# A change to a kernel

A Trainium2 kernel in raw Bass. Each change is traced through the code before it is run; then its result is given, and at the end why.

## The inputs

The reference program's inputs, by name, type and shape:

~~~text
L0_attn_a_hidden_states: float32 [2, 512, 256]
L0_attn_a_x_proj_w: float32 [48, 256]
L0_attn_a_dt_proj_w: float32 [256, 16]
L0_attn_a_dt_proj_b: float32 [256]
L0_attn_a_A_log: float32 [256, 16]
L0_attn_a_D: float32 [256]
L0_attn_b_gamma: float32 [256]
L0_attn_b_Wq: float32 [256, 2048]
L0_attn_b_Wkv: float32 [256, 256]
L0_attn_b_Wo: float32 [2048, 256]
L0_ffn_gate_w: float32 [16, 256]
L0_ffn_Wg: float32 [16, 256, 128]
L0_ffn_Wu: float32 [16, 256, 128]
L0_ffn_Wd: float32 [16, 128, 256]
L0_ffn_sWg: float32 [256, 256]
L0_ffn_sWu: float32 [256, 256]
L0_ffn_sWd: float32 [256, 256]
L1_attn_a_Wq: float32 [2048, 256]
L1_attn_a_Wk: float32 [512, 256]
L1_attn_a_Wv: float32 [512, 256]
L1_attn_a_Wo: float32 [256, 2048]
L1_attn_b_wq: float32 [256, 2048]
L1_attn_b_wk: float32 [256, 2048]
L1_attn_b_wv: float32 [256, 2048]
L1_attn_b_wo: float32 [2048, 256]
L1_ffn_gate_w: float32 [64, 256]
L1_ffn_w_gate: float32 [64, 256, 176]
L1_ffn_w_up: float32 [64, 256, 176]
L1_ffn_w_down: float32 [64, 176, 256]
L1_ffn_sw_gate: float32 [256, 352]
L1_ffn_sw_up: float32 [256, 352]
L1_ffn_sw_down: float32 [352, 256]
~~~

## The kernel

This version passes the check below. Parts that the changes do not touch are left out, as marked.

~~~python
import math
import concourse.bass as bass
from concourse import mybir
F32 = mybir.dt.float32
BF16 = mybir.dt.bfloat16
F32R = mybir.dt.float32r
ALU = mybir.AluOpType
ACT = mybir.ActivationFunctionType
AX = mybir.AxisListType
P = 128
T, H = 1024, 256
SEQ = 512
NSEQ = T // SEQ
NT, NC = T // P, H // P
# ... lines 15 to 21 left out
NE1, TOP1, FF1 = 64, 6, 176
# ... lines 23 to 25 left out
NG1 = NE1 // GE
# ... lines 27 to 30 left out
        self.sem = nc.alloc_semaphore(f"{name}_{nc.next_id()}") if sem is None else sem
        self.prime = prime
class Area:
    def __init__(self, nc, low, high):
        self.nc, self.low, self.high = nc, low, high
    def take(self, name, shape, dtype, top=False):
# ... lines 37 to 39 left out
        if top:
# ... lines 41 to 46 left out
class Stage:
# ... lines 48 to 72 left out
    def joined(self, eng):
        if self.nr:
            eng.sem_inc(self.g.left[(self.nr - 1) % 2].sem, 1)
    def retire(self, pool):
        pool.wait_ge(self.g.left[self.nr % 2].sem, 5 * (self.nr // 2 + 1))
# ... lines 78 to 84 left out
def wait(eng, count, n, i=0, per=0):
    if isinstance(i, int):
# ... lines 87 to 92 left out
class Norm:
    TOTALS = {"stats": NT, "moments": NT, "rooted": NSEQ, "over": NSEQ, "normed": NT, "turned": NT * NC,
              "kept_first": NC, "kept_second": NC, "high": NC * NSEQ, "low": NC * NSEQ}
    def __init__(self, st, g, turn, after=None, gamma=None, again=False, xt=True, xt_first=True):
        self.g, self.turn, self.after, self.gamma, self.again = g, turn, after, gamma, again
# ... lines 98 to 122 left out
        g, c, cut = self.g, self.c, slice(s * NT // 2, (s + 1) * NT // 2)
# ... lines 124 to 129 left out
    def normalise(self, dve, s):
        g, c, cut = self.g, self.c, slice(s * NT // 2, (s + 1) * NT // 2)
        wait(dve, c["rooted"], s + 1)
        dve.reciprocal(g.rstd[:, cut], g.std[:, cut]).then_inc(c["over"].sem, 1)
        wait(dve, c["over"], s + 1)
        wait(dve, c["moments"], (s + 1) * NT // 2)
        for t in self.tiles(s):
            dve.tensor_scalar(g.xn[:, t, :], g.x[:, t, :], g.mv[:, t, 0:1], g.rstd[:, t:t + 1],
                              ALU.subtract, ALU.mult).then_inc(c["normed"].sem, 1)
    def turns(self, pe, s):
        g = self.g
        for c in range(NC):
            for t in self.tiles(s):
                wait(pe, self.c["normed"], t + 1)
                at = t % (NT // 2) * P
                pe.transpose(self.turn(s, c)[:, at:at + P], g.xn[:, t, c * P:(c + 1) * P], g.ident[:, :]) \
                    .then_inc(self.c["turned"].sem, 1)
    def keep(self, eng, s, c, on_vector=False):
# ... lines 148 to 153 left out
        else:
            op = eng.tensor_copy(dst, src) if gamma is None else eng.tensor_scalar(dst, src, gamma, None, ALU.mult)
# ... lines 156 to 162 left out
    def low(self, dve, s, c):
        g, cut = self.g, slice(s * SEQ, (s + 1) * SEQ)
        wait(dve, self.c["high"], s * NC + c + 1)
        src, high, dst = self.turn(s, c), g.xh[:, c, cut].bitcast(F32), g.xl[:, c, cut]
        op = dve.tensor_tensor(dst, src, high, ALU.subtract) if self.gamma is None else \
            dve.scalar_tensor_tensor(dst, src, self.gamma[:, c:c + 1], high, ALU.mult, ALU.subtract)
        op.then_inc(self.c["low"].sem, 1)
    def parts_scalar(self, act, s):
        for kept in (True, False) if self.xt_first else (False, True):
            for c in range(NC):
                if not kept:
                    self.high(act, s, c)
                elif self.xt:
                    if not self.xt_first:
                        wait(act, self.c["low"], s * NC + c + 1)
                    self.keep(act, s, c)
    def parts_vector(self, dve, s):
        for c in range(NC):
            self.low(dve, s, c)
def selective_scan(st, g, d):
    c = st.c = {n: st.count(n) for n in (
        "loaded", "projected", "rows", "split", "dt", "own", "size", "relu", "nega", "minus", "e", "lg", "over",
        "ready", "spread_b", "spread_c", "copied", "decay", "driven", "state", "read", "summed", "gated", "turned",
        "selected", "paced", "left")}
# ... lines 187 to 214 left out
    norm = Norm(st, g, lambda s, k: wide[:, k, s * SEQ:(s + 1) * SEQ], after=lambda t: (g.arrived[t // (NT // 2)], 16))
    st.after = lambda t: (c["left"], t // 2 + 1)
    st.turned_first, st.wide_last = False, True
# ... lines 218 to 228 left out
    def _(pool):
        pool.wait_ge(c["loaded"].sem, 64)
        pool.tensor_copy(pick[:, :, :], pick1[:, :].unsqueeze(2).broadcast_to([A3, HALF, P])) \
            .then_inc(c["selected"].sem, 1)
        def read(i, u):
# ... lines 234 to 236 left out
            for s in range(NSEQ):
                wait(pool, c["state"], 2 * u + s + 1, i, 4)
                pool.tensor_tensor(term[:, k, seq(s)], state[:, k, seq(s)], cs[:, k, seq(s)], ALU.mult) \
# ... lines 240 to 246 left out
    def _(pe):
        norm.turns(pe, 0)
        norm.turns(pe, 1)
# ... lines 250 to 265 left out
        def spread(i, u, n):
            for which in range(2):
# ... lines 268 to 271 left out
                for s in range(NSEQ):
                    row = 2 * i + (n + which * N_STATE)
                    at = slice(row, row + 1) if isinstance(i, int) else bass.ds(row, 1)
# ... lines 275 to 310 left out
    def _(act):
# ... lines 312 to 320 left out
        act.activation(nega[:, :, :], alog, ACT.Exp).then_inc(c["nega"].sem, 1)
        for dc in range(NC):
# ... lines 323 to 328 left out
            act.activation(e[:, dc, :], size[:, dc, :], ACT.Exp, scale=-1.0).then_inc(c["e"].sem, 1)
# ... lines 330 to 332 left out
            act.activation(size[:, dc, :], lg[:, dc, :], ACT.Exp, scale=-1.0).then_inc(c["over"].sem, 1)
        act.wait_ge(c["minus"].sem, 1)
        def decays(i, dc, n):
            u = dc * N_STATE + n
            at = slice(n, n + 1) if isinstance(i, int) else bass.ds(2 * i + n, 1)
            for s in range(NSEQ):
                wait(act, c["state"], 2 * u - 1 + s, i, 4)
                act.sem_inc(c["paced"].sem, 1)
                act.activation(decay[:, seq(s)], delta[:, dc, seq(s)], ACT.Exp, scale=nega[:, dc, at]) \
# ... lines 342 to 353 left out
    def _(dve):
# ... lines 355 to 363 left out
        def link(op):
            n[0] += 1
            op.then_inc(c["own"].sem, 1)
            dve.wait_ge(c["own"].sem, n[0])
        dve.wait_ge(c["rows"].sem, 2)
        link(dve.tensor_copy(part[:, :], rows[0:A3, :]))
        dve.tensor_copy(stack[0:HALF, :], part[0:HALF, :])
        link(dve.tensor_tensor(rest[:, :], rows[0:A3, :], part[:, :], ALU.subtract))
        link(dve.tensor_copy(part[:, :], rest[:, :]))
        dve.tensor_copy(stack[HALF:2 * HALF, :], part[HALF:2 * HALF, :])
        link(dve.tensor_tensor(rest[:, :], rest[:, :], part[:, :], ALU.subtract))
        dve.tensor_copy(stack[2 * HALF:A3, :], rest[2 * HALF:A3, :]).then_inc(c["split"].sem, 1)
        dve.wait_ge(c["nega"].sem, 1)
        dve.tensor_scalar(nega[:, :, :], nega[:, :, :], -1.0, None, ALU.mult).then_inc(c["minus"].sem, 1)
        for dc in range(NC):
            dve.wait_ge(c["e"].sem, dc + 1)
            link(dve.tensor_scalar(lost[:, dc, :], e[:, dc, :], 1.0, 1.0, ALU.add, ALU.subtract))
            link(dve.tensor_tensor(lost[:, dc, :], e[:, dc, :], lost[:, dc, :], ALU.subtract))
            dve.wait_ge(c["over"].sem, dc + 1)
            link(dve.tensor_tensor(lost[:, dc, :], lost[:, dc, :], size[:, dc, :], ALU.mult))
            link(dve.tensor_tensor(lost[:, dc, :], lost[:, dc, :], lg[:, dc, :], ALU.add))
            link(dve.tensor_tensor(delta[:, dc, :], relu[:, dc, :], lost[:, dc, :], ALU.add))
            dve.tensor_tensor(du[:, dc, :], delta[:, dc, :], g.xt[:, dc, :], ALU.mult).then_inc(c["ready"].sem, 1)
        dve.wait_ge(c["ready"].sem, NC)
        def scan(i, dc, n):
# ... lines 389 to 391 left out
            dve.tensor_tensor(drive[:, k, :], du[:, dc, :], wide[:, 0, :], ALU.mult).then_inc(c["driven"].sem, 1)
            wait(dve, c["driven"], u + 1, i, 2)
            for s in range(NSEQ):
                wait(dve, c["read"], 2 * u - 3 + s, i, 4)
                wait(dve, c["decay"], 2 * u + s + 1, i, 4)
                dve.tensor_tensor_scan(state[:, k, seq(s)], decay[:, seq(s)], drive[:, k, seq(s)], 0.0,
                                       ALU.mult, ALU.add).then_inc(c["state"].sem, 1)
        def gate(dc):
            wait(dve, c["summed"], (dc + 1) * N_STATE)
            for s in range(NSEQ):
                dve.scalar_tensor_tensor(mixed[:, dc, seq(s)], g.xt[:, dc, seq(s)], dvec[:, dc:dc + 1],
                                         acc[:, seq(s)], ALU.mult, ALU.add).then_inc(c["gated"].sem, 1)
# ... lines 404 to 412 left out
        for t in range(0, NT, 2):
            dve.wait_ge(c["turned"].sem, NT + t + 2)
            x2 = g.x[:, t:t + 2, :].rearrange("p a h -> p (a h)")
            dve.tensor_tensor(x2, x2, wide[:, t // 4, (t % 4) * H:(t % 4 + 2) * H], ALU.add) \
                .then_inc(c["left"].sem, 1)
            if t == NT // 2 - 2:
                st.next.norm.stats(dve, 0)
def mixture(st, g, d, free, prior):
# ... lines 421 to 439 left out
    score = z4.take("score", [P, NT, NE0], F32, top=True)
    left = z4.take("left", [P, NT, NE0], F32, top=True)
    top = z4.take("top", [P, NT, 8], F32, top=True)
    total = z4.take("total", [P, NT], F32, top=True)
    weight = z4.take("weight", [P, NT, NU0], F32, top=True)
# ... lines 445 to 452 left out
    st.after = after
    st.nearly = (c["added"], 2 * (UNITS - 1))
    st.turned_first, st.wide_last = True, False
    norm = st.norm = Norm(st, g, lambda s, k: g.banks[:, (6 if s else 4) + k, :], after=prior.after)
# ... lines 457 to 465 left out
    def _(pe):
        def logits(s):
# ... lines 468 to 471 left out
            elif prior.wide_last:
                wait(pe, *prior.after(NT - 1))
# ... lines 474 to 502 left out
        if not prior.turned_first:
            norm.turns(pe, 0)
# ... lines 505 to 507 left out
        for u in range(UNITS):
            if u == TURN:
                wait(pe, c["added"], 2 * (TURN - 1))
                norm.turns(pe, 1)
            if u == TURN + 1:
                logits(1)
            if u == NU0 + TURN:
                wait(pe, c["added"], 2 * (u - 1))
                st.next.norm.turns(pe, 0)
            if u == 0:
                wait(pe, *prior.after(NT - 1))
# ... lines 519 to 534 left out
    def _(act):
        def split(n):
            wait(act, full[n % 4], 16 * (n // 4 + 1))
            if n == 2:
                wait(act, *prior.after(NT - 1))
                st.joined(act)
            act.activation(w_high(n), raw[:, n % 4, :], ACT.Copy).then_inc(c["w_high"].sem, 1)
        def gates(s):
            act.wait_ge(c["logits"].sem, s + 1)
            act.activation(score[:, s * HALF:(s + 1) * HALF, :].rearrange("p t e -> p (t e)"),
                           g.banks[:, 6 - 2 * s, 0:HALF * NE0], ACT.Sigmoid).then_inc(c["gates"].sem, 1)
        if not prior.turned_first:
            norm.root(act, 0)
        split(0)
        if not prior.turned_first:
            norm.parts_scalar(act, 0)
        split(1)
        if prior.turned_first:
            act.preload_act_table(ACT.Sqrt)
        norm.root(act, 1)
        act.preload_act_table(ACT.Sigmoid)
        gates(0)
        act.preload_act_table(ACT.Silu)
        for u in range(UNITS):
# ... lines 559 to 562 left out
            act.activation(silu[:, u % 2, :], g.banks[:, 2 * (u % 2), :], ACT.Silu).then_inc(c["silu"].sem, 1)
# ... lines 564 to 566 left out
            if u == TURN:
                norm.parts_scalar(act, 1)
            if u == TURN + 1:
                gates(1)
                act.preload_act_table(ACT.Silu)
            if u == NU0 + 1:
                st.next.norm.root(act, 0)
                act.preload_act_table(ACT.Silu)
            if u == NU0 + TURN:
                st.next.norm.parts_scalar(act, 0)
    @st.gpsimd
    def _(pool):
        st.joined(pool)
        for n in range(NU0):
            wait(pool, c["w_high"], n + 1)
            pool.tensor_tensor(w_low(n), raw[:, n % 4, :], w_high(n).bitcast(F32), ALU.subtract) \
                .then_inc(c["w_low"].sem, 1)
    @st.vector
    def _(dve):
        own = [0]
        def link(op):
            own[0] += 1
            op.then_inc(c["own"].sem, 1)
            dve.wait_ge(c["own"].sem, own[0])
        def route(s):
            cut = slice(s * HALF, (s + 1) * HALF)
            dve.wait_ge(c["gates"].sem, s + 1)
            for t in norm.tiles(s):
                op = dve.max(top[:, t, :], score[:, t, :])
            link(op)
            for t in norm.tiles(s):
                op = dve.match_replace(left[:, t, :], top[:, t, :], score[:, t, :], -1.0)
            link(op)
            link(dve.scalar_tensor_tensor(left[:, cut, :], left[:, cut, :], 0.0, score[:, cut, :], ALU.is_lt, ALU.mult))
            link(dve.reduce_sum(total[:, cut], left[:, cut, :], axis=AX.X))
            link(dve.tensor_scalar(total[:, cut], total[:, cut], 1e-6, None, ALU.add))
            link(dve.reciprocal(total[:, cut], total[:, cut]))
            link(dve.tensor_scalar(total[:, cut], total[:, cut], ROUTED_SCALE, None, ALU.mult))
            link(dve.tensor_tensor(weight[:, cut, 0:NE0], left[:, cut, :],
                                   total[:, cut].unsqueeze(2).broadcast_to([P, HALF, NE0]), ALU.mult))
        def product(u):
            wait(dve, c["silu"], u + 1)
            wait(dve, c["low"], u - 1)
            dve.tensor_tensor(inner[:, u % 2, :], silu[:, u % 2, :], g.banks[:, 2 * (u % 2) + 1, :], ALU.mult) \
                .then_inc(c["prod"].sem, 1)
        def inner_low(u):
            wait(dve, c["high"], u + 1)
            dve.tensor_tensor(inner_lo[:, u % 2, :], inner[:, u % 2, :], inner_hi[:, u % 2, :].bitcast(F32),
                              ALU.subtract).then_inc(c["low"].sem, 1)
        def add(u):
            s, n = u // NU0, u % NU0
            wait(dve, c["down"], u + 1)
            for t in range(HALF):
# ... lines 620 to 622 left out
                last = dve.scalar_tensor_tensor(x, outs(u)[:, t, :], weight[:, s * HALF + t, n:n + 1], x,
                                                ALU.mult, ALU.add)
                if t % 2 == 1:
                    last.then_inc(c["added"].sem, 1)
        if not prior.turned_first:
            norm.normalise(dve, 0)
        norm.stats(dve, 1)
        if not prior.turned_first:
            norm.parts_vector(dve, 0)
# ... lines 632 to 637 left out
        for u in range(1, UNITS):
# ... lines 639 to 641 left out
            if u == TURN:
                norm.parts_vector(dve, 1)
# ... lines 644 to 649 left out
            if u == NU0 + TURN:
                st.next.norm.parts_vector(dve, 0)
        add(UNITS - 1)
def attention(st, g, d, prior, name, kv_every, window, gamma=None, again=False):
# ... lines 654 to 658 left out
    NQ = SEQ // P
# ... lines 660 to 682 left out
    c = st.c = {n: st.count(n, p) for n, p in (
        ("loaded", 0), ("wo_even", 0), ("wo_odd", 0), ("wo_high", 0), ("wo_low", 2), ("o_high", 0), ("o_low", 0),
        ("o_used", 0), ("wq_even", 0), ("wq_odd", 0), ("kv_even", 0), ("kv_odd", 0), ("ready", 0), ("turns", 0),
# ... lines 686 to 688 left out
        ("vproj", 4), ("vkept", 4), ("scores", 8), ("peak", 0), ("expd", 8), ("recip", 0), ("normed", 0), ("normed_v", 0),
        ("turned", 8), ("pt_v", 8), ("pt_a", 8), ("values", 6), ("okept", 4), ("left", 0))}
# ... lines 691 to 703 left out
    wk_lo = (z3 if PAIRED else z4).take("wk_lo", [P, KVSLOTS, NC, P], F32R, top=PAIRED)
# ... lines 705 to 710 left out
    if PAIRED:
        wv_hi = z3.take("wv_hi", [P, NC, 2 * P], F32R, top=PAIRED)
        wv_lo = z3.take("wv_lo", [P, NC, 2 * P], F32R, top=PAIRED)
    prob = z3.take("prob", [P, NSEQ, WIDTH], F32)
    pt = z3.take("pt", [P, NSEQ, NQ, PTW], F32)
    peak = z4.take("peak", [P, NSEQ, NQ], F32)
    sums = z4.take("sums", [P, NSEQ, NQ], F32)
# ... lines 718 to 721 left out
    norm = st.norm = Norm(st, g, lambda s, k: banks[:, (0 if s else 6) + k, :], after=prior.after, gamma=gamma, again=again,
                          xt=not PAIRED, xt_first=False)
    st.after = lambda t: (c["left"], t // 2 + 1)
    st.turned_first, st.wide_last = True, False
# ... lines 726 to 728 left out
    def cosed_at(i, m, r):
        if isinstance(i, int) and i * BODY + m == 0:
# ... lines 731 to 742 left out
    def value_steps(i, n):
        if not PAIRED:
            return []
        if n % 4 == 3 and (not isinstance(i, int) or i * BODY + n + 1 < UNITS):
# ... lines 747 to 749 left out
    def _(sp):
        def load(i, h):
            at = bass.ds(i * U + h, 1) if not isinstance(i, int) else slice(i * U + h, i * U + h + 1)
# ... lines 753 to 781 left out
    def _(pe):
# ... lines 783 to 828 left out
        def score(i, m, gi):
# ... lines 830 to 833 left out
            wait(pe, c["expd"], NG * (m - 1) + gi + 1, i, NG * BODY)
# ... lines 835 to 863 left out
        def sum_values(i, n):
# ... lines 865 to 873 left out
            if not VBANK:
                m = min(n + 2, UNITS - i * BODY) if isinstance(i, int) else n + 2
# ... lines 876 to 884 left out
            last.then_inc(c["values"].sem, 1)
        def out_half(u):
            t, half = u // 2, u % 2
            wait(pe, c["wo_low"], HEADS)
            wait(pe, c["o_low"], u + 1)
            to = banks[:, t // 2, (t % 2) * H:(t % 2 + 1) * H]
            for h in range(WO):
                o_hi, o_lo = high_head(u, h), o_low_half(u)[:, h, :]
                hi, lo = (w[:, half * WO + h, :] for w in (wo_hi, wo_lo))
                pe.matmul(to, o_hi, hi, start=(half == h == 0), stop=False)
                pe.matmul(to, o_hi, lo, start=False, stop=False)
                last = pe.matmul(to, o_lo, hi, start=False, stop=(half == 1 and h == WO - 1))
            last.then_inc(c["o_used"].sem, 1)
        def slot(i, n):
            static = isinstance(i, int)
# ... lines 900 to 906 stand in the diff
            if static and i == LOOPS and n == BODY - 1:
                wait(pe, c["expd"], NG * UNITS)
                out_half(0)
            for gi in range(NG):
                if live(n + 1):
                    score(i, n + 1, gi)
                if live(n):
                    turn(i, n, gi)
            for q in value_steps(i, n)[:1]:
                value_step(i, q)
            if live(n + 3):
                rope_unit(i, n + 3, 0)
                if kv(n + 3):
                    rope_unit(i, n + 3, 1)
            if live(n):
                sum_values(i, n)
            if static and i == LOOPS and n == BODY - 1:
                out_half(1)
            for q in value_steps(i, n)[1:]:
                value_step(i, q)
            if not PAIRED and live(n + 2) and kv(n + 2) and not (static and i == 0 and n == -2):
                value_unit(i, n + 2)
        if not prior.turned_first:
            norm.turns(pe, 0)
        norm.wait_parts(pe, 0)
        wait(pe, *prior.nearly)
# ... lines 933 to 938 stand in the diff
        for n in range(-2, 0):
            slot(0, n)
        with pe.Fori(0, LOOPS) as i:
            for n in range(BODY):
                slot(i, n)
        for n in range(BODY):
            slot(LOOPS, n)
        for u in range(2, 2 * NT):
            if u == 13:
                st.next.norm.turns(pe, 0)
            out_half(u)
    def o_half(u):
        return o[:, (u % 2) * WO:(u % 2 + 1) * WO, u // 2 * P:(u // 2 + 1) * P]
    def o_low_half(u):
        return o_low[:, (u % 2) * WO:(u % 2 + 1) * WO, u // 2 * P:(u // 2 + 1) * P]
# ... lines 954 to 965 left out
    def head_at(i, h):
        return bass.ds(i * U + h, 1) if not isinstance(i, int) else slice(i * U + h, i * U + h + 1)
# ... lines 968 to 988 left out
    def _(act):
        for n in ("swapped", "part_high", "expd", "pt_a", "okept", "vkept", "wq_high", "wk_high", "wv_high"):
# ... lines 991 to 1005 left out
        def swap_halves(i, m, which):
            r = before(m, "rope") + which
            wait(act, c["proj"], r + 1, i, per_rope)
            wait(act, c["rotated"], r - 1, i, per_rope)
            act.activation(swap[0:P // 2, r % 2, :], p_bank[r % 2][P // 2:P, :], ACT.Copy)
            act.activation(swap[P // 2:P, r % 2, :], p_bank[r % 2][0:P // 2, :], ACT.Copy) \
                .then_inc(c["swapped"].sem, 1)
# ... lines 1013 to 1029 left out
        def exps(i, m, gi):
            s = m % NSEQ
            wait(act, c["peak"], NG * m + gi + 1, i, NG * BODY)
            wait(act, c["turned"], NG * (m - 2) + gi + 1, i, NG * BODY)
            for t in groups[gi]:
                n = len(keys[t]) * P
                last = act.activation(prob[:, s, cols[t]:cols[t] + n], s_bank[gi][:, psum_col[t]:psum_col[t] + n],
                                      ACT.Exp, bias=peak[:, s, t:t + 1], accum_out=sums[:, s, t:t + 1])
            last.then_inc(c["expd"].sem, 1)
        def slot(i, n):
            static = isinstance(i, int)
# ... lines 1041 to 1057 left out
            if live(n + 3):
                swap_halves(i, n + 3, 0)
                if kv(n + 3):
                    swap_halves(i, n + 3, 1)
# ... lines 1062 to 1074 left out
                act.activation(v[:, m % NSEQ].rearrange("p t n -> p (t n)"), v_bank, ACT.Copy) \
                    .then_inc(c["vkept"].sem, 1)
        def o_high(u):
            wait(act, c["proj"], before(BODY, "rope") + LOOPS * per_rope)
            wait(act, c["okept"], UNITS // 2 + 1 if u == 0 else UNITS - 1 if u < NT else UNITS)
            wait(act, c["o_used"], u - 1)
            act.activation(high_half(u), o_half(u).rearrange("p (a h) n -> p a h n", a=2), ACT.Copy) \
                .then_inc(c["o_high"].sem, 1)
        if not prior.turned_first:
            norm.root(act, 0)
        st.joined(act)
        weights_high(0, 0)
        if not prior.turned_first:
            norm.parts_scalar(act, 0)
        if prior.turned_first:
# ... lines 1090 to 1102 stand in the diff
            for n in range(BODY):
                slot(i, n)
        for n in range(BODY):
            slot(LOOPS, n)
            if n in (BODY - 3, BODY - 2):
                o_high(n - (BODY - 3))
        for u in range(2, 2 * NT):
            o_high(u)
            if u == 11:
                st.next.norm.root(act, 0)
            if u == 14:
                st.next.norm.parts_scalar(act, 0)
    @st.vector
    def _(dve):
        if not prior.turned_first:
            norm.normalise(dve, 0)
        norm.stats(dve, 1)
        if not prior.turned_first:
            norm.parts_vector(dve, 0)
        st.joined(dve)
        dve.wait_ge(c["loaded"].sem, 48)
        dve.tensor_scalar(mask[:, :, :], mask1[:, :, :], NEG, None, ALU.mult) \
# ... lines 1125 to 1127 left out
        def peaks(i, m, gi):
            s = m % NSEQ
            wait(dve, c["scores"], NG * m + gi + 1, i, NG * BODY)
            wait(dve, c["expd"], NG * (m - 2) + gi + 1, i, NG * BODY)
            for t in groups[gi]:
                last = dve.reduce_max(peak[:, s, t:t + 1],
                                      s_bank[gi][:, psum_col[t]:psum_col[t] + len(keys[t]) * P],
                                      axis=AX.X, negate=True)
            last.then_inc(c["peak"].sem, 1)
        def recips(i, m, gi):
            s = m % NSEQ
            wait(dve, c["expd"], NG * m + gi + 1, i, NG * BODY)
            cut = slice(groups[gi][0], groups[gi][-1] + 1)
            dve.reciprocal(recip[:, s, cut], sums[:, s, cut]).then_inc(c["recip"].sem, 1)
        def rope_low(i, m, which):
# ... lines 1143 to 1146 left out
            dve.tensor_tensor(lo[:, s, :], cosed_at(i, m, r), hi[:, s, :].bitcast(F32), ALU.subtract) \
                .then_inc(c["part_low"].sem, 1)
        def rotate(i, m, which):
# ... lines 1150 to 1152 left out
            dve.tensor_tensor(cosed_at(i, m, r), p_bank[r % 2], ropes[:, which, 0, :], ALU.mult) \
                .then_inc(c["cosed"].sem, 1)
            dve.tensor_tensor(swap[:, r % 2, :], swap[:, r % 2, :], ropes[:, which, 1, :], ALU.mult) \
                .then_inc(c["sined"].sem, 1)
        def slot(i, n):
            static = isinstance(i, int)
# ... lines 1159 to 1167 left out
            if live(n + 1):
# ... lines 1169 to 1171 left out
                for t in groups[-1]:
                    row = prob[:, s, cols[t]:cols[t] + len(keys[t]) * P]
                    last = dve.tensor_scalar(row, row, recip[:, s, t:t + 1], None, ALU.mult)
# ... lines 1175 to 1180 left out
                rotate(i, n + 3, 0)
                if kv(n + 3):
                    rotate(i, n + 3, 1)
            if n % NSEQ == 0 and live(n + 4):
                out_low(i, n + 4)
        def out_low(i, m):
            h = m // NSEQ
            wait(dve, c["wo_high"], h + 1, i, U)
            dve.tensor_tensor(wo_lo[:, head_at(i, h), :], wo[:, h % 2:h % 2 + 1, :],
                              wo_hi[:, head_at(i, h), :].bitcast(F32), ALU.subtract).then_inc(c["wo_low"].sem, 1)
        def o_low(u):
            wait(dve, c["o_high"], u + 1)
            half = o_half(u).rearrange("p (a h) n -> p a h n", a=2)
            to = o_low_half(u).rearrange("p (a h) n -> p a h n", a=2)
            dve.tensor_tensor(to, half, high_half(u).bitcast(F32), ALU.subtract).then_inc(c["o_low"].sem, 1)
# ... lines 1196 to 1203 stand in the diff
            for n in range(BODY):
                slot(i, n)
        for n in range(BODY):
            slot(LOOPS, n)
            if n in (BODY - 3, BODY - 2):
                o_low(n - (BODY - 3))
        def add_out(pair):
            dve.wait_ge(c["o_used"].sem, 4 * (pair + 1))
            x2 = g.x[:, 2 * pair:2 * pair + 2, :].rearrange("p a h -> p (a h)")
            dve.tensor_tensor(x2, x2, banks[:, pair, :], ALU.add).then_inc(c["left"].sem, 1)
        for u in range(2, 2 * NT):
            o_low(u)
            if u >= 5 and u % 4 == 1:
                add_out(u // 4 - 1)
            if u == 9:
# ... lines 1219 to 1221 left out
            if u == 15:
                st.next.norm.parts_vector(dve, 0)
        add_out(NT // 2 - 1)
    @st.gpsimd
    def _(pool):
        for n in ("rotated", "wq_low", "wk_low", "wv_low"):
            pool.sem_inc(c[n].sem, c[n].prime)
        def weights_low(i, m):
            h = m // NSEQ
            wait(pool, c["wq_high"], h + 1, i, U)
            pool.tensor_tensor(wq_lo[:, h % 2], wq[:, h % 2], wq_hi[:, h % 2].bitcast(F32), ALU.subtract) \
                .then_inc(c["wq_low"].sem, 1)
            if has_kv(m) and (kv_every < HEADS or m == 0):
# ... lines 1235 to 1237 left out
                pool.tensor_tensor(wk_lo[:, k], wkv[:, k, 0], wk_hi[:, k].bitcast(F32), ALU.subtract) \
                    .then_inc(c["wk_low"].sem, 1)
        def norms(i, m, gi):
            s = m % NSEQ
            wait(pool, c["recip"], NG * m + gi + 1, i, NG * BODY)
            pool.sem_inc(c["turns"].sem, 1)
            for t in groups[gi]:
                part = prob[:, s, cols[t]:cols[t] + len(keys[t]) * P]
                last = pool.tensor_scalar(part, part, recip[:, s, t:t + 1], None, ALU.mult)
            last.then_inc(c["normed"].sem, 1)
        def value_weights_low(i, h):
# ... lines 1249 to 1251 left out
            pool.tensor_tensor(wv_lo[:, :, cut], wkv[:, k, 1], wv_hi[:, :, cut].bitcast(F32), ALU.subtract) \
# ... lines 1253 to 1259 left out
        def slot(i, n):
            static = isinstance(i, int)
# ... lines 1262 to 1268 left out
            if PAIRED and n % 4 in (1, 2) and live(n + 4 - n % 4):
                value_weights_low(i, (n + 4) // 2 if n % 4 == 2 else (n + 3) // 2)
            if live(n + 3):
                rotated(i, n + 3, 0)
                if kv(n + 3):
                    rotated(i, n + 3, 1)
        st.joined(pool)
        weights_low(0, 0)
        for n in range(-3, 0):
            slot(0, n)
        with pool.Fori(0, LOOPS) as i:
            for n in range(BODY):
                slot(i, n)
        for n in range(BODY):
            slot(LOOPS, n)
def capacity_mixture(st, g, d, prior, free, opened, out=None):
# ... lines 1285 to 1291 stand in the diff
        ("kept0", 4), ("kept1", 4), ("inner", 4), ("silu", 4), ("acted", 4), ("turned", 4), ("moved", 4),
        ("down", 4), ("split", 4), ("summed", 4), ("chain", 0), ("parted", 0), ("added", 0), ("stored", 0))}
    gu_full, d_full = ([c[f"{w}_{n}"] for n in ("first", "second", "third", "fourth")] for w in ("gu", "d"))
    SENTINEL, FLOOR = 3e38, -3e38
    HT = NT // NSEQ
    BODY = 4
    HALF = BODY // 2
    LOOPS = NG1 // BODY - 1
    z1, z2, z3, z4 = st.areas()
    wgu, wd = [], []
    for area in (z3, z3, z1, z1):
        wgu.append(area.take("wgu", [P, GE, NC, 2 * FF1], F32))
        wd.append(area.take("wd", [HF1, GE, 2, H], F32))
    router = z3.take("router", [P, NC, NE1], F32)
    ranks1 = z3.take("ranks", [P, 2 * P], F32)
    ranks = z3.take("ranks_b", [P, 2 * P], BF16)
    slot1 = z3.take("slot1", [P, CAP], F32)
    own = z3.take("own", [P, GE * 3], F32)
    peak = z3.take("peak", [P, NT], F32)
    sums = z3.take("sums", [P, NT], F32)
    wtmp = z3.take("wtmp", [P, 2, GE * 3], F32)
    wslot = z3.take("wslot", [P, 2], F32)
    top = z3.take("top", [P, NT, 8], F32)
    maskb = z3.take("maskb", [P, NT, NE1], BF16)
    ahead = z3.take("ahead", [P, NT, NE1], BF16)
    score = z1.take("score", [P, NT, NE1 + 2], F32)
    left = z1.take("left", [P, NT, NE1 + 2], F32)
    place = z1.take("place", [P, NT, NE1], F32)
    wrest = z1.take("wrest", [P, NT, NE1], F32)
    wpart = z1.take("wpart", [P, NT, NE1], BF16)
    wparts = z1.take("wparts", [P, NT, NE1, 3], BF16)
# ... lines 1323 to 1350 left out
    norm = st.norm = Norm(st, g, lambda s, k: banks[:, (2 if s else 0) + k, :], after=prior.after)
    st.after = lambda t: (c["added"], t // 2 + 1)
    st.nearly = (c["added"], 1)
    st.turned_first, st.wide_last = False, False
    wparts_g = wparts[:, :, :, :].rearrange("p t (n e) c -> p t n (e c)", e=GE)
    b_sh = g.banks[:, 0:4, :]
    @st.sync
    def _(sp):
# ... lines 1359 to 1364 left out
        def load(i, k):
            at = bass.ds(BODY * i + k, 1) if not isinstance(i, int) else slice(BODY * i + k, BODY * i + k + 1)
# ... lines 1367 to 1369 left out
            if isinstance(i, int):
# ... lines 1371 to 1386 left out
    def live(i, m):
        return not isinstance(i, int) or 0 <= i * BODY + m < NG1
    @st.tensor
    def _(pe):
        for n in ("inner", "down", "gathered", "weighed", "spread0", "spread1", "turned", "summed"):
            pe.sem_inc(c[n].sem, c[n].prime)
        def logits(s):
            norm.wait_xt(pe, s)
            for t in norm.tiles(s):
                for kc in range(NC):
                    last = pe.matmul(banks[:, s, t % HT * NE1:(t % HT + 1) * NE1], g.xt[:, kc, t * P:(t + 1) * P],
                                     router[:, kc, :], start=(kc == 0), stop=(kc == NC - 1))
            last.then_inc(c["logits"].sem, 1)
        def count_places():
            pe.wait_ge(c["masked"].sem, 1)
            for t in range(NT):
                pe.matmul(banks[:, 2, t * NE1:(t + 1) * NE1], ranks[:, 0:P], maskb[:, t, :], start=True, stop=False)
                last = pe.matmul(banks[:, 2, t * NE1:(t + 1) * NE1], ranks[:, P:], ahead[:, t, :],
# ... lines 1405 to 1421 left out
        pe.wait_ge(c["sw_low"].sem, 1)
        shared(0)
        wait(pe, *prior.after(NT - 1))
        st.joined(pe)
        norm.turns(pe, 1)
# ... lines 1427 to 1435 left out
        pe.wait_ge(c["sw_low"].sem, 2)
# ... lines 1437 to 1443 left out
                pe.matmul(acc[:, t, :], shin_hi[:, j, cut], shd_lo[:, j, :], start=False, stop=True,
                          skip_group_check=True)
                pe.matmul(acc[:, t, :], shin_lo[:, j, cut], shd_hi[:, j, :], start=False, stop=True,
                          skip_group_check=True)
        pe.wait_ge(c["parted"].sem, 1)
        def gather(i, q):
            wait(pe, c["paired"], 2 * q + 2, i, BODY)
            wait(pe, c["buffered"], q, i, HALF)
            for hc in range(NC):
                for t in range(NT):
                    for part in (x_hi, x_lo):
                        last = pe.matmul(b_gather[:, hc * 2 * P:(hc + 1) * 2 * P], part[:, t, hc * P:(hc + 1) * P],
                                         pair[:, t, :], start=(t == 0 and part is x_hi),
                                         stop=(t == NT - 1 and part is x_lo))
            last.then_inc(c["gathered"].sem, 1)
# ... lines 1459 to 1464 stand in the diff
                                 start=(t == 0), stop=(t == NT - 1))
            last.then_inc(c["weighed"].sem, 1)
        def spread(i, m, half):
            k = m % 2
            if half == 0:
                wait(pe, c["picked"], m + 1, i, BODY)
            wait(pe, c["kept1" if half == 0 else "kept0"], m + half, i, BODY)
            for j in range(4):
                t = 4 * half + j
                last = pe.matmul(b_spread[:, j * P:(j + 1) * P], pick[:, k, t, :], g.identb[:, :],
                                 start=True, stop=True)
            last.then_inc(c[f"spread{half}"].sem, 1)
        def inner(i, n):
            k = n % 2
            wait(pe, gu_full[n % BODY], 16 * (n // BODY) + 16, i, 16)
# ... lines 1480 to 1503 left out
        def sum_up(i, n):
# ... lines 1505 to 1508 left out
            for t in range(NT):
# ... lines 1510 to 1512 left out
                if isinstance(i, int) and i == LOOPS and n == BODY - 1 and t == NT // 2 - 1:
# ... lines 1514 to 1540 left out
    def _(act):
        for n in ("buffered", "silu", "moved", "kept1"):
            act.sem_inc(c[n].sem, c[n].prime)
        def shared_silu(n):
            act.wait_ge(c["sinner"].sem, n + 1)
            wait(act, c["sprod"], n - 1)
            act.activation(shsilu[:, n % 2, :], b_sh[:, (n % 2) * 2, :], ACT.Silu).then_inc(c["ssilu"].sem, 1)
        def shared_high(n):
            s, j = n // NSH, n % NSH
            act.wait_ge(c["sprod"].sem, n + 1)
            act.activation(shin_hi[:, j, s * SEQ:(s + 1) * SEQ], shinner[:, n % 2, :], ACT.Copy) \
                .then_inc(c["shigh"].sem, 1)
        st.joined(act)
        norm.root(act, 1)
        shared_silu(0)
        norm.parts_scalar(act, 1)
# ... lines 1557 to 1570 stand in the diff
                wait(act, c["acted"], n, i, BODY)
                act.activation(silu[:, :], b_inner[:, 0:FF1], ACT.Silu).then_inc(c["silu"].sem, 1)
            if n % 2 == 1 and live(i, n + 1):
                q = (n + 1) // 2
                wait(act, c["gathered"], q + 1, i, HALF)
                wait(act, c["inner"], n + 1, i, BODY)
                act.activation(buf[:, :, :].rearrange("p c s -> p (c s)"), b_gather, ACT.Copy) \
                    .then_inc(c["buffered"].sem, 1)
            if live(i, n):
                wait(act, c["turned"], n + 1, i, BODY)
                wait(act, c["down"], n, i, BODY)
                act.activation(actt[:, :, :].rearrange("p c s -> p (c s)"), b_turn, ACT.Copy) \
                    .then_inc(c["moved"].sem, 1)
                m = n + BODY - 1
                if live(i, m) and (not isinstance(i, int) or i * BODY + m >= BODY):
                    at = bass.ds(BODY * i + m, 1) if not isinstance(i, int) else slice(BODY * i + m, BODY * i + m + 1)
# ... lines 1587 to 1601 left out
        if st.next:
            act.preload_act_table(ACT.Sqrt)
    @st.gpsimd
    def _(pool):
        st.joined(pool)
        pool.wait_ge(c["shared_w"].sem, 32)
        for n, (w, hi, lo) in enumerate(((shgu, shgu_hi, shgu_lo), (shd, shd_hi, shd_lo))):
            w, hi, lo = (a[tuple([slice(None)] * len(a.shape))] for a in (w, hi, lo))
            pool.tensor_copy(hi, w).then_inc(c["sw_high"].sem, 1)
            pool.wait_ge(c["sw_high"].sem, n + 1)
            pool.tensor_tensor(lo, w, hi.bitcast(F32), ALU.subtract).then_inc(c["sw_low"].sem, 1)
        for n in range(NSH * NSEQ):
# ... lines 1614 to 1616 left out
            pool.tensor_tensor(shin_lo[:, j, cut], shinner[:, n % 2, :], shin_hi[:, j, cut].bitcast(F32),
                               ALU.subtract).then_inc(c["slow"].sem, 1)
    @st.vector
    def _(dve):
# ... lines 1621 to 1623 left out
        def link(op):
            done[0] += 1
            op.then_inc(c["own_v"].sem, 1)
            dve.wait_ge(c["own_v"].sem, done[0])
        norm.stats(dve, 1)
        st.joined(dve)
        def shared_product(n):
            dve.wait_ge(c["ssilu"].sem, n + 1)
            wait(dve, c["slow"], n - 1)
            dve.tensor_tensor(shinner[:, n % 2, :], shsilu[:, n % 2, :],
                              b_sh[:, (n % 2) * 2 + 1, :], ALU.mult).then_inc(c["sprod"].sem, 1)
        dve.memset(score[:, :, NE1:], SENTINEL)
        dve.memset(ahead[:, 0, :], 0.0)
        dve.wait_ge(c["loaded"].sem, 64)
        dve.tensor_copy(ranks[:, :], ranks1[:, :])
        def choose(s):
            cut, bank = slice(s * HT, (s + 1) * HT), banks[:, s, 0:HT * NE1].rearrange("p (t e) -> p t e", e=NE1)
            dve.wait_ge(c["logits"].sem, s + 1)
            link(dve.tensor_copy(score[:, cut, 0:NE1], bank))
# ... lines 1643 to 1652 stand in the diff
            link(op)
            link(dve.tensor_scalar(maskb[:, cut, :], left[:, cut, 0:NE1], FLOOR / 2, None, ALU.is_lt))
        def count_ahead(first, beyond):
            for t in range(first, beyond):
                op = dve.tensor_tensor(ahead[:, t, :], ahead[:, t - 1, :], maskb[:, t - 1, :], ALU.add)
                if t < NT - 1:
                    link(op)
            if beyond == NT:
                op.then_inc(c["masked"].sem, 1)
        norm.normalise(dve, 1)
        norm.wait_xn(dve)
        shared_product(0)
        choose(0)
        norm.parts_vector(dve, 1)
        count_ahead(1, HT + 1)
# ... lines 1668 to 1688 stand in the diff
            link(dve.tensor_tensor(wrest[:, :, :], wrest[:, :, :], wpart[:, :, :], ALU.subtract))
# ... lines 1690 to 1696 stand in the diff
                .then_inc(c["xrest"].sem, 1)
            dve.wait_ge(c["xrest"].sem, 1)
            dve.sem_inc(c["parted"].sem, 1)
        def picks(i, m):
            wait(dve, c["spread1"], m - 1, i, BODY)
            at = bass.ds((BODY * i + m) * GE, GE) if not isinstance(i, int) \
                else slice((BODY * i + m) * GE, (BODY * i + m + 1) * GE)
            dve.tensor_tensor(pick[:, m % 2].rearrange("p t (e s) -> p t e s", s=CAP),
                              place[:, :, at].unsqueeze(3).broadcast_to([P, NT, GE, CAP]),
                              slot1[:, :].unsqueeze(1).unsqueeze(1).broadcast_to([P, NT, GE, CAP]),
                              ALU.is_equal).then_inc(c["picked"].sem, 1)
        def pairs(i, q, half):
            if half == 0:
                wait(dve, c["gathered"], q, i, HALF)
            at = bass.ds((BODY * i + 2 * q) * GE, 2 * GE) if not isinstance(i, int) \
                else slice((BODY * i + 2 * q) * GE, (BODY * i + 2 * q + 2) * GE)
            cut = slice(half * NT // 2, (half + 1) * NT // 2)
            dve.tensor_tensor(pair[:, cut, :].rearrange("p t (e s) -> p t e s", s=CAP),
                              place[:, cut, at].unsqueeze(3).broadcast_to([P, NT // 2, 2 * GE, CAP]),
                              slot1[:, :].unsqueeze(1).unsqueeze(1)
                              .broadcast_to([P, NT // 2, 2 * GE, CAP]), ALU.is_equal).then_inc(c["paired"].sem, 1)
        def slot(i, n):
            if n % 2 == 0 and live(i, n + 2):
                pairs(i, (n + 2) // 2, 0)
            if live(i, n):
                wait(dve, c["silu"], n + 1, i, BODY)
                wait(dve, c["turned"], n, i, BODY)
                dve.tensor_tensor(acted[:, :], silu[:, :], b_inner[:, FF1:2 * FF1], ALU.mult) \
                    .then_inc(c["acted"].sem, 1)
            if live(i, n + 1):
# ... lines 1727 to 1732 left out
                dve.tensor_tensor_reduce(out=wtmp[:, m % 2, :], in0=b_weight, in1=own[:, :], scale=1.0, scalar=0.0,
                                         op0=ALU.mult, op1=ALU.add, accum_out=wslot[:, m % 2:m % 2 + 1]) \
                    .then_inc(c["sloted"].sem, 1)
            if live(i, n + 2):
                picks(i, n + 2)
            if live(i, n):
                k = n % 2
                wait(dve, c["down"], n + 1, i, BODY)
                wait(dve, c["sloted"], n + 1, i, BODY)
                wait(dve, c["summed"], n - 1, i, BODY)
                dve.tensor_scalar(y[:, :], b_out, wslot[:, k:k + 1], None, ALU.mult).then_inc(c["chain"].sem, 1)
                dve.tensor_scalar(yparts[:, k, 0, :], b_out, wslot[:, k:k + 1], None, ALU.mult) \
                    .then_inc(c["chain"].sem, 1)
                wait(dve, c["chain"], 2 * n + 2, i, 2 * BODY)
                dve.tensor_tensor(yparts[:, k, 1, :], y[:, :], yparts[:, k, 0, :].bitcast(F32), ALU.subtract) \
# ... lines 1748 to 1758 stand in the diff
        with dve.Fori(1, LOOPS) as i:
            for n in range(BODY):
                slot(i, n)
        for n in range(BODY):
            slot(LOOPS, n)
        for t in range(0, NT, 2):
            wait(dve, c["summed"], NG1 + t // (NT // 2))
            x2 = g.x[:, t:t + 2, :].rearrange("p a h -> p (a h)")
            dve.tensor_tensor(x2, x2, acc[:, t:t + 2, :].rearrange("p a h -> p (a h)"), ALU.add) \
                .then_inc(c["added"].sem, 1)
            if t == NT // 2 - 2 and st.next:
                st.next.norm.stats(dve, 0)
class Shared:
    pass
def hybrid_layers_kernel(nc, ins, out):
# ... lines 1774 to 1796 left out
    g.norm = {n: nc.alloc_semaphore(f"norm_{n}_{nc.next_id()}") for n in Norm.TOTALS}
    g.keeping = 0
    g.cleared, g.left = Count(nc, "cleared"), [Count(nc, "left_even"), Count(nc, "left_odd")]
    with nc.psum_tensor("banks", [P, 8, SEQ], F32) as g.banks, nc.Block() as block:
# ... lines 1801 to 1803 left out
        mixture(mix_a, g, ins, free=(scan.c["ready"], NC), prior=scan)
# ... lines 1805 to 1807 left out
        mixture(mix_b, g, ins, free=(mqa.c["okept"], HEADS * NSEQ), prior=mqa)
# ... lines 1809 to 1883 left out
def kernel(**inputs):
# ... lines 1885 to 1928 left out
    weights = {
# ... lines 1930 to 1933 left out
    for n, (wq, wk, wv, wo) in weights.items():
# ... lines 1935 to 1960 left out
~~~

## The check

Each version is built for the chip and then run in the instruction-level simulator with its race detector on. The run must end, and the outputs must be finite and agree with the reference within bounds. A version can fail by a data race, a semaphore race, a deadlock, NaN or inf, wrong values, a read of memory that it has not written, or a refusal by the build. The simulator fills memory that was never written with NaN and refuses most reads of bytes that still belong to an earlier tile. The race detector takes semaphore waits and drains, with what follows from them, as order. Queue order serves between TensorE's matmuls and transposes, except in the row-tile case below; on another engine it does not order a compute instruction's write after an earlier compute instruction's read, whatever the distance. It also counts as data races, when nothing orders them, two engines on one PSUM bank and 32-partition quadrant, reads included; two matmuls from different row tiles of one tiling mode into one bank and quadrant; and two Pool instructions in which different Q7 cores both read or both write the same 16 partitions, the cores being counted from each operand's start partition. A wait on an engine's compute instruction covers its earlier compute instructions. Most reads of SBUF or PSUM bytes last written under another tensor's name are refused, padding included.

## Change 1, to the kernel above

~~~diff
--- before.py
+++ after.py
@@ -900,7 +900,8 @@
             live = lambda m: not static or 0 <= i * BODY + m < UNITS
             kv = lambda m: has_kv(m) and (kv_every < HEADS or static and i * BODY + m < NSEQ)
             if static and i == 0 and n == -2:
-                norm.turns(pe, 1)
+                if prior.turned_first:
+                    norm.turns(pe, 1)
                 norm.wait_parts(pe, 1)
             if static and i == 0 and n == -1:
                 pe.wait_ge(c["ready"].sem, 1)
@@ -933,6 +934,8 @@
         rope_unit(0, 0, 0)
         wait(pe, *prior.after(NT - 1))
         st.joined(pe)
+        if not prior.turned_first:
+            norm.turns(pe, 1)
         rope_unit(0, 0, 1)
         if not PAIRED:
             value_unit(0, 0)
@@ -1090,13 +1093,17 @@
             act.preload_act_table(ACT.Sqrt)
             swap_halves(0, 0, 0)
             norm.root(act, 1)
+            act.preload_act_table(ACT.Exp)
+            swap_halves(0, 0, 1)
+            norm.parts_scalar(act, 1)
         else:
             norm.root(act, 1)
+            act.preload_act_table(ACT.Exp)
             swap_halves(0, 0, 0)
-        swap_halves(0, 0, 1)
+            norm.parts_scalar(act, 1)
+            swap_halves(0, 0, 1)
         if PAIRED:
             value_weights_high(0, 0)
-        norm.parts_scalar(act, 1)
         for n in range(-2, 0):
             slot(0, n)
         with act.Fori(0, LOOPS) as i:
@@ -1196,8 +1203,8 @@
         norm.normalise(dve, 1)
         out_low(0, 0)
         rotate(0, 0, 0)
+        norm.parts_vector(dve, 1)
         rotate(0, 0, 1)
-        norm.parts_vector(dve, 1)
         for n in range(-2, 0):
             slot(0, n)
         with dve.Fori(0, LOOPS) as i:
@@ -1285,7 +1292,7 @@
     c = st.c = {n: st.count(n, p) for n, p in (
         ("loaded", 0), ("own_v", 0), ("logits", 0), ("shared_w", 0), ("peak", 0), ("expd", 0), ("masked", 0),
         ("places", 0), ("sparts", 0), ("routed", 0), ("sinner", 0), ("ssilu", 0), ("sprod", 0), ("shigh", 0), ("slow", 0),
-        ("sw_high", 0), ("sw_low", 0), ("xpart", 0), ("xrest", 0),
+        ("sw_high", 0), ("sw_low", 0), ("xpart", 0), ("xrest", 0), ("wparted", 0),
         ("gu_first", 0), ("gu_second", 0), ("gu_third", 0), ("gu_fourth", 0),
         ("d_first", 0), ("d_second", 0), ("d_third", 0), ("d_fourth", 0),
         ("picked", 4), ("paired", 4), ("gathered", 4), ("weighed", 4), ("buffered", 4), ("sloted", 4), ("spread0", 4), ("spread1", 4),
@@ -1459,6 +1466,8 @@
         def weigh(i, m):
             k = m % 2
             wait(pe, c["sloted"], m, i, BODY)
+            if isinstance(i, int) and i == m == 0:
+                pe.wait_ge(c["wparted"].sem, 1)
             at = bass.ds(BODY * i + m, 1) if not isinstance(i, int) else slice(BODY * i + m, BODY * i + m + 1)
             for t in range(NT):
                 last = pe.matmul(b_weight, pick[:, k, t, :], wparts_g[:, t, at, :].rearrange("p o w -> p (o w)"),
@@ -1557,14 +1566,13 @@
         shared_high(0)
         for n in range(1, NSH * NSEQ):
             shared_silu(n)
-            if n == 4:
+            shared_high(n)
+            if n == 3:
                 norm.wait_xn(act)
                 act.activation(x_hi[:, :, :], g.xn[:, :, :], ACT.Copy).then_inc(c["xpart"].sem, 1)
-            shared_high(n)
-            if n == 2:
-                act.wait_ge(c["peak"].sem, 1)
-                act.activation(wrest[:, :, :], wrest[:, :, :], ACT.Exp).then_inc(c["expd"].sem, 1)
-                act.preload_act_table(ACT.Silu)
+        act.wait_ge(c["peak"].sem, 1)
+        act.activation(wrest[:, :, :], wrest[:, :, :], ACT.Exp).then_inc(c["expd"].sem, 1)
+        act.preload_act_table(ACT.Silu)
         def slot(i, n):
             if live(i, n):
                 wait(act, c["inner"], n + 1, i, BODY)
@@ -1643,10 +1651,8 @@
             for t in norm.tiles(s):
                 op = dve.max(top[:, t, :], score[:, t, 0:NE1])
             link(op)
-            op = dve.tensor_tensor(wrest[:, cut, :], score[:, cut, 0:NE1],
-                                   top[:, cut, 0:1].broadcast_to([P, HT, NE1]), ALU.subtract)
             if s == 1:
-                op.then_inc(c["peak"].sem, 1)
+                shared_product(2)
             link(dve.memset(top[:, cut, TOP1:], SENTINEL))
             for t in norm.tiles(s):
                 op = dve.match_replace(left[:, t, :], top[:, t, :], score[:, t, :], FLOOR)
@@ -1668,21 +1674,22 @@
         shared_product(1)
         choose(1)
         count_ahead(HT + 1, NT)
-        shared_product(2)
+        dve.tensor_tensor(wrest[:, :, :], score[:, :, 0:NE1], top[:, :, 0:1].broadcast_to([P, NT, NE1]),
+                          ALU.subtract).then_inc(c["peak"].sem, 1)
         shared_product(3)
         dve.wait_ge(c["places"].sem, 1)
         link(dve.tensor_scalar(place[:, :, :].rearrange("p t e -> p (t e)"), banks[:, 2, :], 1.0, 2.0 * CAP,
                                ALU.add, ALU.min))
         link(dve.tensor_tensor(place[:, :, :], place[:, :, :], maskb[:, :, :], ALU.mult))
-        dve.wait_ge(c["expd"].sem, 1)
-        link(dve.reduce_sum(sums[:, :], wrest[:, :, :], axis=AX.X))
-        link(dve.reciprocal(sums[:, :], sums[:, :]))
         shared_product(4)
-        link(dve.scalar_tensor_tensor(wrest[:, :, :], left[:, :, 0:NE1], FLOOR / 2, wrest[:, :, :],
-                                      ALU.is_lt, ALU.mult))
-        link(dve.tensor_tensor(wrest[:, :, :], wrest[:, :, :],
-                               sums[:, :].unsqueeze(2).broadcast_to([P, NT, NE1]), ALU.mult))
-        shared_product(5)
+        def weights():
+            dve.wait_ge(c["expd"].sem, 1)
+            link(dve.reduce_sum(sums[:, :], wrest[:, :, :], axis=AX.X))
+            link(dve.reciprocal(sums[:, :], sums[:, :]))
+            link(dve.scalar_tensor_tensor(wrest[:, :, :], left[:, :, 0:NE1], FLOOR / 2, wrest[:, :, :],
+                                          ALU.is_lt, ALU.mult))
+            link(dve.tensor_tensor(wrest[:, :, :], wrest[:, :, :],
+                                   sums[:, :].unsqueeze(2).broadcast_to([P, NT, NE1]), ALU.mult))
         def split_weights():
             link(dve.tensor_copy(wpart[:, :, :], wrest[:, :, :]))
             dve.tensor_copy(wparts[:, :, :, 0], wpart[:, :, :])
@@ -1690,7 +1697,7 @@
             link(dve.tensor_copy(wpart[:, :, :], wrest[:, :, :]))
             dve.tensor_copy(wparts[:, :, :, 1], wpart[:, :, :])
             link(dve.tensor_tensor(wrest[:, :, :], wrest[:, :, :], wpart[:, :, :], ALU.subtract))
-            link(dve.tensor_copy(wparts[:, :, :, 2], wrest[:, :, :]))
+            dve.tensor_copy(wparts[:, :, :, 2], wrest[:, :, :]).then_inc(c["wparted"].sem, 1)
         def rest_of_tokens():
             dve.wait_ge(c["xpart"].sem, 1)
             dve.tensor_tensor(x_lo[:, :, :], g.xn[:, :, :], x_hi[:, :, :].bitcast(F32), ALU.subtract) \
@@ -1748,11 +1755,13 @@
                     .then_inc(c["split"].sem, 1)
             if n % 2 == 0 and live(i, n + 2):
                 pairs(i, (n + 2) // 2, 1)
+        picks(0, 0)
+        shared_product(5)
         pairs(0, 0, 0)
         pairs(0, 0, 1)
-        picks(0, 0)
+        rest_of_tokens()
+        weights()
         split_weights()
-        rest_of_tokens()
         slot(0, -1)
         for n in range(BODY):
             slot(0, n)
~~~

### Trace

1. The diff, hunk by hunk.
 - Attention PE: `norm.turns(pe, 1)` (`banks` 0 and 1) stays in slot(0, -2) only if `prior.turned_first`. Otherwise it follows `st.joined(pe)`, before `rope_unit(0, 0, 1)`.
 - Attention ACT: Exp preloads are added, and `parts_scalar(act, 1)` moves before `value_weights_high`; in the else branch it also moves before `swap_halves(0, 0, 1)`.
 - Attention DVE: `parts_vector(dve, 1)` moves before `rotate(0, 0, 1)`.
 - Capacity: a count `wparted` is added, waited by `weigh(0, 0)`.
 - Capacity ACT: `x_hi` is made after `shared_high(3)`, and Exp on `wrest` after the loop.
 - Capacity DVE: `wrest` is formed once, after `count_ahead`; `shared_product(2)` goes inside `choose(1)`; `weights()` gathers the normalisation.
 - The last copy of `wparts` increments `wparted` instead of linking.
 - The order becomes picks, product 5, pairs, `rest_of_tokens`, `weights`, `split_weights`.

2. Attention, prior not turned first. Does PE's early transpose wait on something behind it? `turns` waits `normed` up to t+1 = 8. ACT issues `norm.root(act, 1)` before `swap_halves(0, 0, 0)`, and DVE issues `normalise(dve, 1)` before `rotate(0, 0, 0)`. Neither needs rope 1. PE's rope 0 is already issued, so swap 0's `proj` wait for 1 is met. ACT's high parts need transposes from both chunks, and these now stand before rope 1. DVE rotates 0 and then makes low parts from those highs. ACT then swaps 1. The chain is acyclic.

3. Attention, prior turned first. ACT swaps 1, with `wait(act, c["rotated"], 0)`, which emits no wait. It then waits in `parts_scalar(act, 1)` for PE's slot(0, -2). PE reaches that slot after rope 1, and after `value_unit(0, 0)` if not PAIRED. DVE is held in `parts_vector(1)` before rotate 1. Pool at slot -3 may be held on `rotated(0, 0, 1)`, but `weights_low(0, 0)` is already issued. The printed lines show PE needing no rotated result before the turn; `rope_unit` and `value_unit` bodies are left out.

4. PAIRED: Pool slot -3 has n % 4 = 1 and calls `value_weights_low(0, 0)`, whose high half ACT now makes after `parts_scalar(1)`. With `xt=not PAIRED` false, that call only makes highs and waits on transposes. PE's turn stands before `rope_unit(0, 0, 1)` here, so ACT proceeds and Pool follows. No cycle is found.

5. Are `banks` 0 and 1 free at the earlier turn? PE has done `wait(pe, *prior.after(NT - 1))`. In a capacity prior that is the last `added`, issued by DVE after waiting for PE's last `summed`. The first-half parts read `banks` 6 and 7. Old code put transposes into 0 and 1 after ropes 0 and 1 without an evident drain, so the rope banks cannot be these unless a left-out wait exists. Column halves of `xh` are separate: `cut` for s=1 is 512:1024, while rope 0 and 1 of unit 0 work after `wait_parts(pe, 0)`. `wait_parts(pe, 1)` still guards the second half. Nothing unguarded shows here.

6. Activation tables: swaps and parts use Copy, which the Trainium skill (ScalarE: Activation LUTs) counts among fillers in every set. A preload between Sqrt and Copy cannot alter a value. The later capacity Exp is followed by a Silu preload, before the slots' Silu.

7. Capacity `wrest`. Who supplies both halves? `choose(0)` and `choose(1)` each link the `score` copy and the eight-wide max. The memset touches `top[:, cut, TOP1:]`, columns 6 and 7, so column 0 is intact. The single subtraction has shape [P, 8, 64] and increments `peak` once; ACT waits for 1. DVE next reads `wrest` only after `expd`, which follows ACT's wait on `peak`. The write and ACT's in-place Exp are ordered.

8. `shared_product(2)` inside `choose(1)`. It waits `ssilu` 3 and `slow` 1. ACT's `shared_high(1)` needs `sprod` 2, given by `shared_product(1)` just before `choose(1)`; `shared_silu(2)` needs `sprod` 1 and `sinner` 3. Pool's low part 0 needs `shigh` 1, already reachable. The question is whether PE issues shared 2 before `count_places`, which waits `masked`: DVE raises `masked` only after this product. The PE order is in the left-out lines 1427 to 1435, so no cycle can be shown. Shared 2 belongs to the first half (n // NSH), judging by `s, j = n // NSH, n % NSH`, if NSH is 3 as products 0 to 5 say with NSEQ = 2, and needs no second-half parts.

9. ACT and DVE after that. Product 3 raises `sprod` to 4, `shared_high(3)` runs, `x_hi` is copied after `wait_xn`, then silu 4. DVE waits `places`, makes `place`, and product 4 waits `ssilu` 5 and `slow` 3. High 4 sees `sprod` 5. DVE issues picks with `spread1` at -1, then product 5, which waits `ssilu` 6 and `slow` 4. ACT's high 5 sees `sprod` 6, then `peak`, then Exp. DVE's pairs and `rest_of_tokens` need only `xpart`, raised before silu 4. `weights` waits `expd`. The middle and last trips close with no engine facing another.

10. Does `parted` still protect what PE reads after it? It now precedes the weight split. `gather` reads `x_hi`, `x_lo` and `pair`: `xrest` precedes `parted`, and `paired` 2 covers both pair halves. `spread` reads `pick` behind `picked`. `weigh(0, 0)` reads `wparts` and `pick[0]` and now waits `wparted` 1, fired by the last copy; the earlier two copies and the picks are covered by that same wait. PE is in order, so later weighs are behind it.

11. Can PE's wait hang? DVE's slot(0, -1) waits for the first weight only after `split_weights` is issued, so `wparted` needs nothing from PE past `parted`. Within the split, each link's wait also covers the unlinked copy before it, so `wpart` is not overwritten while being read. The dropped final link guards no later write of `wrest` in printed lines.

12. Do the moved writes land in live bytes? `x_lo` now precedes the last use of `left` and `wrest`. Those two are separate `z1.take` calls; the placement of `x_lo` and the z1 load waits are left out. `place` has been read out of its bank before `parted`, so slots' PSUM writes cannot meet that read.

13. Forecast: no fault follows from the printed lines. The riskiest new access is PE's read of `wparts` after the early `parted`, closed by `pe.wait_ge(c["wparted"].sem, 1)`. The residual risk is the unseen PE position of shared 2 against `count_places`, which would be a deadlock. A pass is expected.

Verdict before the run: it passes the check (chance of passing: 77 in 100).

### Result

The version passed the check. It also gave the right result on a Trainium2 chip.

## Why change 1 passed

A near version failed with a data race:

~~~text
RaceCondition: Single-core race (core 0)
READ(wparts_530_531) without proper synchronization with prior op WRITE(wparts_530_531) which is DVE instruction #1848, but this READ is only synchronized with DVE instructions through #1842.
Prior Instruction I-15681 : DVE TensorCopy wait:S[own_v_432]>=23 out=[dt.bfloat16@wparts_530_531_set:[[1536, 128], [3, 512]]] in=[dt.bfloat16@wpart_528_529_set:[[512, 128], [1, 512]]] 
[cut]
~~~

From that version to this one:

~~~diff
--- before.py
+++ after.py
@@ -1293,5 +1293,5 @@
         ("loaded", 0), ("own_v", 0), ("logits", 0), ("shared_w", 0), ("peak", 0), ("expd", 0), ("masked", 0),
         ("places", 0), ("sparts", 0), ("routed", 0), ("sinner", 0), ("ssilu", 0), ("sprod", 0), ("shigh", 0), ("slow", 0),
-        ("sw_high", 0), ("sw_low", 0), ("xpart", 0), ("xrest", 0),
+        ("sw_high", 0), ("sw_low", 0), ("xpart", 0), ("xrest", 0), ("wparted", 0),
         ("gu_first", 0), ("gu_second", 0), ("gu_third", 0), ("gu_fourth", 0),
         ("d_first", 0), ("d_second", 0), ("d_third", 0), ("d_fourth", 0),
@@ -1467,4 +1467,6 @@
             k = m % 2
             wait(pe, c["sloted"], m, i, BODY)
+            if isinstance(i, int) and i == m == 0:
+                pe.wait_ge(c["wparted"].sem, 1)
             at = bass.ds(BODY * i + m, 1) if not isinstance(i, int) else slice(BODY * i + m, BODY * i + m + 1)
             for t in range(NT):
@@ -1696,5 +1698,5 @@
             dve.tensor_copy(wparts[:, :, :, 1], wpart[:, :, :])
             link(dve.tensor_tensor(wrest[:, :, :], wrest[:, :, :], wpart[:, :, :], ALU.subtract))
-            link(dve.tensor_copy(wparts[:, :, :, 2], wrest[:, :, :]))
+            dve.tensor_copy(wparts[:, :, :, 2], wrest[:, :, :]).then_inc(c["wparted"].sem, 1)
         def rest_of_tokens():
             dve.wait_ge(c["xpart"].sem, 1)
~~~

The change could most easily have broken where `rest_of_tokens()` moved ahead of `weights()` and `split_weights()`. PE's `pe.wait_ge(c["parted"].sem, 1)` precedes the weighing matmuls. Once `parted` is raised before the split, it no longer covers the three copies into `wparts`, which `weigh` reads through `wparts_g`.

The near version shows exactly this. Its READ of `wparts` is synchronized with DVE only through #1842, while the write is DVE #1848, a TensorCopy with output step 3 from `wpart`.

This version raises `wparted` on the last copy, `dve.tensor_copy(wparts[:, :, :, 2], wrest[:, :, :]).then_inc(c["wparted"].sem, 1)`, and `weigh(0, 0)` does `pe.wait_ge(c["wparted"].sem, 1)` before its first matmul. By the check's statement, a wait on an engine's compute instruction covers its earlier compute instructions, so all three copies are covered; later weighs follow on PE. In the passing kernel before the change, `split_weights()` stood before `rest_of_tokens()`, so `parted` covered the copies.

The rule that decides, that a wait orders only what was issued up to the incremented instruction, comes from the check's text and the message.

The trace in hindsight. The forecast was right. Step 10 decided it: `parted` now precedes the split and `wparted` closes the gap. One loose claim is in step 5: "PE has done `wait(pe, *prior.after(NT - 1))`" is true of the line's position, but that step's claim that "the rope banks cannot be these" rested on a guess about left-out lines. Steps 3 and 8 also rested on left-out lines: the `rope_unit` and `value_unit` bodies, and PE's place for shared 2 against `count_places`. Step 12 left the placement of `x_lo` open. The pass settles in the simulator that neither order deadlocks and that no race is found on those banks or on `x_lo`. The recounted values, `sprod` 4, 5 and 6 and `wrest` [P, 8, 64], hold.

To carry over. When a block that raises a semaphore is moved ahead of other writes on its engine, list every later reader that relied on that semaphore and check that each write now behind it is covered, for instance by a waited increment on it or on a later compute instruction of its engine.
